# A change to a kernel

A Trainium2 kernel in raw Bass for eight cores. Each change is traced through the code before it is run; then its result is given, and at the end why.

## The inputs

From the reference program:

~~~python
kernel_name = 'mk_conv_seq_d1_conv_nhwc64_785c9d'
~~~

The reference program's inputs, by name, type and shape, before any split over the cores:

~~~text
x: float32 [2, 256, 64, 64]
L0_conv_spiral_eye: float32 [4096, 4096]
L0_conv_despiral_eye: float32 [4096, 4096]
L0_conv_despiral_r_eye: float32 [4096, 4096]
L0_conv_ln_gamma: float32 [256]
L0_conv_ln_beta: float32 [256]
L0_conv_m1_in_proj: float32 [256, 1024]
L0_conv_m1_conv_w: float32 [512, 4]
L0_conv_m1_conv_b: float32 [512]
L0_conv_m1_x_proj: float32 [512, 48]
L0_conv_m1_dt_w: float32 [16, 512]
L0_conv_m1_dt_b: float32 [512]
L0_conv_m1_A_log: float32 [512, 16]
L0_conv_m1_D: float32 [512]
L0_conv_m1_out_proj: float32 [512, 256]
L0_conv_m2_in_proj: float32 [256, 1024]
L0_conv_m2_conv_w: float32 [512, 4]
L0_conv_m2_conv_b: float32 [512]
L0_conv_m2_x_proj: float32 [512, 48]
L0_conv_m2_dt_w: float32 [16, 512]
L0_conv_m2_dt_b: float32 [512]
L0_conv_m2_A_log: float32 [512, 16]
L0_conv_m2_D: float32 [512]
L0_conv_m2_out_proj: float32 [512, 256]
L0_conv_conv_w: float32 [256, 512]
L0_conv_conv_b: float32 [256]
~~~

## The kernel

This version passes the check below. Parts that the changes do not touch are left out, as marked.

~~~python
from contextlib import ExitStack
import concourse.bass as bass
from concourse import mybir
F32 = mybir.dt.float32
BF16 = mybir.dt.bfloat16
I32 = mybir.dt.int32
ALU = mybir.AluOpType
ACT = mybir.ActivationFunctionType
CORES = 8
P = 128
BATCH, DIM, L = 2, 256, 4096
DIRS = 2
SHARES = CORES // BATCH
LO = L // SHARES
DIN, DS, DTR, TAPS = 512, 16, 16, 4
T = 512
NCH = L // T
KD = DIM // P
KI = DIN // P
# ... lines 20 to 22 left out
UNITS = DIRS * NCH
# ... lines 24 to 28 left out
W = 2 * DS
LAG = 2
RING = 5
BC_RING = 4
EYE_RING = 4
X_RING = 4
STEPS = {0: [("x2", 2)], 1: [("x3", 2)], 3: [("t0", -1), ("t1", -1), ("t2", -1), ("t3", -1)], 4: [("c0", 2)],
         5: [("c1", 2)], 6: [("d0", 1), ("d1", 1)], 7: [("d2", 1), ("d3", 1)], 8: [("c2", 2)], 9: [("c3", 2)],
# ... lines 37 to 56 stand in the diff
class Carve:
    def __init__(self, arena):
        self.arena, self.at = arena, 0
    def take(self, n):
        a = self.arena[:, self.at:self.at + n]
        self.at += n
        assert self.at <= self.arena.shape[1]
        return a
class Early:
    TILES = 3
    def __init__(self, arena, sem):
# ... lines 68 to 70 left out
        folds = Carve(arena[:, self.folds_at:words - L])
        self.op_t = [folds.take(KD * DIN).rearrange("p (k n) -> p k n", k=KD) for _ in range(DIRS)]
        self.cw_t = [folds.take(KD * DIM).rearrange("p (k n) -> p k n", k=KD) for _ in range(DIRS)]
        self.eyes_at = self.folds_at - self.TILES * L
# ... lines 75 to 87 stand in the diff
        return Carve(arena[:, self.free_at:self.eyes_at])
    def load_x_weights(self, queue, t, d):
        queue.dma_start(self.w_in[:, :, 0:DIN], t["in_proj"][d][:, :, 0:DIN]).then_inc(self.w_x_ld, 16)
# ... lines 91 to 100 stand in the diff
            return ctx.enter_context(nc.semaphore(name))
        def psum(name, shape):
            return ctx.enter_context(nc.psum_tensor(name, shape, F32))
        y_ps = psum("y_ps", [P, KI, T])
        da_ps = psum("da_ps", [P, 2, T])
        g_ps = psum("g_ps", [P, 2, T])
        words = 52 * 1024 - 512
# ... lines 108 to 120 stand in the diff
    iota = early.iota
    eye = c.take(EYE_RING * L).rearrange("p (i n) -> p i n", i=EYE_RING)
    copied = c.take(L // 2).bitcast(BF16)
    marked = early.eye[:, early.TILES - 1]
    mark, total, good, clipped = c.take(NT), c.take(NT), c.take(NT), c.take(NT)
    count, ones, eps = c.take(1), c.take(1), c.take(1)
    ident, rev, gb = early.ident, c.take(P), c.take(2 * KD)
# ... lines 128 to 134 left out
    iota_ld, const_ld = sem("iota_ld"), sem("const_ld")
    eye_ld = [sem(f"eye_ld{i}") for i in range(EYE_RING)]
    x_got = [sem(f"x_got{i}") for i in range(X_RING)]
    mark_done, total_done, zeroed, link_done, counted = (
        sem("mark_done"), sem("total_done"), sem("zeroed"), sem("link_done"), sem("counted"))
    clip_done, row_ready, stat_done, mv_done = sem("clip_done"), sem("row_ready"), sem("stat_done"), sem("mv_done")
    ln_done, rstd_done, xn_done = sem("ln_done"), sem("rstd_done"), sem("xn_done")
    tr_done, tr_used, xt_out = sem("tr_done"), sem("tr_used"), [sem("xt_out0"), sem("xt_out1")]
    STATS, NORM, TAKE = 2, 3, 4
    with nc.Block() as block:
        @block.sync
        def _(sp):
            sp.dma_start(iota, t["iota"].to_broadcast([P, L])).then_inc(iota_ld, 16)
            for i in range(NT):
# ... lines 149 to 151 left out
                sp.dma_start(eye[:, i % EYE_RING], t["eyes"][i]).then_inc(eye_ld[i % EYE_RING], 16)
                if i == EYE_RING:
# ... lines 154 to 167 stand in the diff
        @block.vector
        def _(dve):
            def find(i):
# ... lines 171 to 173 left out
                nc.vector.scalar_tensor_tensor(marked, eye[:, i % EYE_RING], 0.0, iota, ALU.not_equal,
                                               ALU.mult, accum_out=mark[:, i:i + 1]).then_inc(mark_done, 1)
# ... lines 176 to 189 left out
            def normalise(i):
                dve.wait_ge(rstd_done, i + 1)
                dve.wait_ge(mv_done, i + 1)
                if i >= 2:
# ... lines 194 to 200 stand in the diff
            nc.vector.memset(total, 0.0).then_inc(zeroed, 1)
            dve.wait_ge(zeroed, 4)
# ... lines 203 to 225 left out
        def _(act):
# ... lines 227 to 269 left out
        def _(pe):
# ... lines 271 to 284 left out
        def _(pool):
# ... lines 286 to 292 left out
def dense_prologue(nc, t, arena, early, y_ps, g_ps, xt_scr, perm, sem):
    c = early.free(arena)
    ident, rev, gb, eps = c.take(P), c.take(P), c.take(2 * KD), c.take(1)
# ... lines 296 to 303 left out
    const_ld, x_ld, s_ld = sem("dense_const_ld"), sem("dense_x_ld"), [sem("s_ld0"), sem("s_ld1")]
# ... lines 305 to 308 left out
    with nc.Block() as block:
        @block.sync
        def _(sp):
# ... lines 312 to 331 left out
        def _(pe):
# ... lines 333 to 358 left out
        def _(dve):
            gathered = dve.value_load(perm[0:1, 0:1], min_val=0, max_val=1)
            with dve.If(gathered == 0):
                nc.vector.memset(eps, EPS).then_inc(eps_set, 1)
                for i in range(NT):
                    dve.wait_ge(acc_done, i + 1)
                    nc.vector.bn_stats(stats[:, i % 2], y_ps[:, i % 2, 0:DIM]).then_inc(stat_done, 1)
# ... lines 366 to 371 left out
                    nc.vector.tensor_scalar(xn[:, i % 2], y_ps[:, i % 2, 0:DIM], mv[:, i % 2, 0:1],
                                            rstd[:, i % 2:i % 2 + 1], ALU.subtract, ALU.mult).then_inc(xn_done, 1)
        @block.scalar
        def _(act):
# ... lines 376 to 386 left out
            with act.If(gathered == 0):
# ... lines 388 to 390 left out
                for i in range(NT):
# ... lines 392 to 394 left out
                    nc.scalar.activation(rstd[:, i % 2:i % 2 + 1], lnv[:, i % 2:i % 2 + 1], ACT.Exp,
                                         scale=-0.5).then_inc(rstd_done, 1)
# ... lines 397 to 404 stand in the diff
    conv_w = [a[:, 0:KI * TAPS].rearrange("p (k a) -> p k a", k=KI) for a in small]
    conv_b = [a[:, KI * TAPS:KI * (TAPS + 1)] for a in small]
    dt_b = [a[:, KI * (TAPS + 1):KI * (TAPS + 2)] for a in small]
    d_skip = [a[:, KI * (TAPS + 2):KI * (TAPS + 3)] for a in small]
# ... lines 409 to 412 left out
    skip_diag = [c.take(KI * P).rearrange("p (k n) -> p k n", k=KI) for _ in range(DIRS)]
    w_out = [c.take(KI * DIM).rearrange("p (k n) -> p k n", k=KI) for _ in range(DIRS)]
    x_in = [c.take(KD * T).rearrange("p (k n) -> p k n", k=KD) for _ in range(2)]
    x_pre = c.take(KI * (T + PAD)).rearrange("p (k n) -> p k n", k=KI)
    xs = [c.take(KI * T).rearrange("p (k n) -> p k n", k=KI) for _ in range(2)]
    zs = [c.take(KI * T).rearrange("p (k n) -> p k n", k=KI)]
    dt_x = c.take(KI * T).rearrange("p (k n) -> p k n", k=KI)
    y_tok = dt_x
# ... lines 421 to 428 stand in the diff
    mark_half = c.take(2 * DIRS * NTO).rearrange("p (h i) -> p h i", h=2)
    count, ones = c.take(1), c.take(1)
    marked = u[0].rearrange("p k n -> p (k n)")
    copied = delta[1].rearrange("p k n -> p (k n)").bitcast(BF16)
    late = Carve(arena[:, early.eyes_at:])
    u.append(late.take(KI * T).rearrange("p (k n) -> p k n", k=KI))
    hb = [late.take(KI * T).rearrange("p (k n) -> p k n", k=KI) for _ in range(RING)]
    assert early.eyes_at + late.at == early.folds_at
    b_bc = [late.take(T) for _ in range(BC_RING)]
    c_bc = [late.take(T) for _ in range(BC_RING)]
    zs.append(late.take(KI * T).rearrange("p (k n) -> p k n", k=KI))
    yg = late.take(KI * T).rearrange("p (k n) -> p k n", k=KI)
    small_ld, fold_ld, eye_ld = early.small_ld, early.fold_ld, early.eye_ld
    cleared, diag_ready, a_exped, a_ready = sem("cleared"), sem("diag_ready"), sem("a_exped"), sem("a_ready")
    x_ld = [sem("xin_ld0"), sem("xin_ld1")]
# ... lines 444 to 465 stand in the diff
            for b in range(2):
                sp.dma_start(x_in[b], xt_scr[b].rearrange("p (k n) -> p k n", k=KD)).then_inc(x_ld[b], 16)
            for i in range(TILES - 1, DIRS * NTO):
                if i >= TILES:
# ... lines 470 to 494 stand in the diff
                at = INDEX[kind, n, s]
                bank = g_ps[:, at % 2]
                if at >= 2:
                    pe.wait_ge(taken, at - 1)
                if kind == "w":
# ... lines 500 to 510 stand in the diff
                        pe.wait_ge(x_ld[n % 2], 16 * (n // 2 + 1))
                        if n % NCH == 0:
                            pe.wait_ge(early.w_x_ld, 16 * (n // NCH + 1))
                    if kind == "z0":
                        pe.wait_ge(early.w_z_ld, 16 * (n // NCH + 1))
# ... lines 516 to 519 left out
                elif kind[0] == "c":
                    j = int(kind[1])
                    if kind == "c0":
                        pe.wait_ge(diag_ready, n // NCH + 1)
                    for a in range(TAPS):
                        m = nc.tensor.matmul(bank, conv_diag[:, j, a], x_pre[:, j, a:a + T],
                                             start=(a == 0), stop=(a == TAPS - 1))
                elif kind == "proj":
# ... lines 528 to 539 stand in the diff
                    if j == 0:
                        pe.wait_ge(y_out, TC * (n + 1))
                    for q in range(TC):
                        m = nc.tensor.transpose(bank[:, q * P:(q + 1) * P], y_tok[:, q, j * P:(j + 1) * P], ident)
                else:
                    i = int(kind[1])
                    if i == 0:
                        pe.wait_ge(gated, KI * (n + 1))
                    for q in range(2):
                        for k in range(KI):
                            tok = (2 * i + q) * P
                            m = nc.tensor.matmul(bank[:, q * DIM:(q + 1) * DIM], yg[:, k, tok:tok + P],
# ... lines 552 to 561 stand in the diff
                                         skip_group_check=True)
                if k == KI - 1:
                    m.then_inc(summed, 1)
            def skips(n):
                if n == 0:
                    pe.wait_ge(cleared, 1)
                    pe.wait_ge(perm_set, 1)
                for q in range(TC):
                    if n:
                        pe.wait_ge(y_out, TC * (n - 1) + q + 1)
# ... lines 572 to 578 stand in the diff
            pe.wait_ge(link_done, 5)
            nc.tensor.matmul(y_ps[0:1, 0, 0:1], ones, count, start=True, stop=True).then_inc(counted, 1)
            for n in range(UNITS):
                for s in range(DS):
# ... lines 583 to 597 left out
        def _(act):
# ... lines 599 to 610 stand in the diff
                    act.wait_ge(carried, n - n // NCH)
                if kind == "c0" and n >= 2:
                    act.wait_ge(u_ready, n - 1)
                if kind[0] == "z" and n >= 2:
                    act.wait_ge(gated, KI * (n - 2) + int(kind[1]) + 1)
                if kind == "d0" and n:
# ... lines 617 to 629 stand in the diff
                    j = int(kind[1])
                    if kind == "c3" and (n + 1) % NCH:
                        nc.scalar.activation(x_pre[:, :, 0:PAD], x_pre[:, :, T:T + PAD], ACT.Copy).then_inc(carried, 1)
                    m = nc.scalar.activation(xs[n % 2][:, j], bank, ACT.Identity, bias=conv_b[n // NCH][:, j:j + 1])
# ... lines 634 to 640 stand in the diff
                elif kind[0] == "t":
                    m = nc.scalar.activation(yg[:, int(kind[1])], bank, ACT.Copy)
                else:
# ... lines 644 to 656 stand in the diff
            def silu_x(n):
                act.wait_ge(taken, took("c3", n))
                nc.scalar.activation(xs[n % 2], xs[n % 2], ACT.Silu).then_inc(silu_x_done, 1)
            def silu_z(n):
                act.wait_ge(taken, took("z3", n))
                nc.scalar.activation(zs[n % 2], zs[n % 2], ACT.Silu).then_inc(silu_z_done, 1)
            def softplus(i, n):
                of = i % 2
                blocks = slice(of * (KI // 2), (of + 1) * (KI // 2))
                half = delta[n % 2][:, blocks]
                if i < 2:
                    act.wait_ge(taken, took(("d1", "d3")[i], n))
                if i >= 2:
                    act.wait_ge(soft, SOFTS * n + i - 1)
                if i < 2:
                    nc.scalar.activation(half, dt_x[:, blocks], ACT.Relu, scale=-1.0, bias=clip).then_inc(soft, 1)
# ... lines 673 to 676 left out
            act.wait_ge(small_ld, 16 * DIRS)
            for d in range(DIRS):
                nc.scalar.activation(a_exp[d], a_log[d], ACT.Exp).then_inc(a_exped, 1)
            act.wait_ge(cleared, 1)
            def row_sums(i):
# ... lines 682 to 684 left out
                nc.scalar.activation(copied, eye[:, i % TILES], ACT.Copy,
                                     accum_out=total[:, i:i + 1]).then_inc(total_done, 1)
            tiles = list(range(DIRS * NTO))
            for at, p in enumerate(FOLDED + FIRST_FRONT):
# ... lines 689 to 703 stand in the diff
            while tiles:
# ... lines 705 to 708 left out
            for n in range(UNITS):
                act.wait_ge(delta_ready, n + 1)
                front = n + 1 < UNITS
                for s in range(DS):
                    todo = step_products(n, s)
# ... lines 714 to 774 stand in the diff
                pool.wait_ge(res_out, 16 * NCH)
                pool.wait_ge(bu_ready, UNITS * DS)
                for i in range(NTO):
                    pool.indirect_dma_start(u[1].rearrange("p k n -> p (k n)")[:, i * DIM:(i + 1) * DIM], None, tok_scr[0:L],
                                            bass.IndirectOffsetOnAxis(ap=rows[:, NT + i:NT + i + 1], axis=0)
# ... lines 780 to 813 stand in the diff
            nc.vector.memset(total, 0.0)
            nc.vector.memset(x_pre[:, :, 0:PAD], 0.0)
            for d in range(DIRS):
                nc.vector.memset(state[d], 0.0)
# ... lines 818 to 825 stand in the diff
                nc.vector.tensor_scalar(a_neg[d].rearrange("p k s -> p (k s)"), a_exp[d], -1.0, None,
                                        ALU.mult).then_inc(a_ready, 1)
            dve.wait_ge(cleared, 1)
            def find(i):
                for half in range(2):
# ... lines 831 to 835 left out
                    nc.vector.scalar_tensor_tensor(marked, eye[:, i % TILES, cols], 0.0, iota[:, cols], ALU.not_equal,
# ... lines 837 to 845 stand in the diff
                ins.then_inc(link_done, 1)
# ... lines 847 to 851 left out
            link(nc.vector.scalar_tensor_tensor(good, mark, 2.0 * MARK, good, ALU.is_lt, ALU.mult))
            link(nc.vector.scalar_tensor_tensor(good, total, 1.0, good, ALU.is_equal, ALU.mult))
            link(nc.vector.reduce_sum(count, good, mybir.AxisListType.X))
# ... lines 855 to 900 stand in the diff
                nc.vector.tensor_tensor(yg[:, k], yg[:, k], zs[(UNITS - 1) % 2][:, k], ALU.mult).then_inc(gated, 1)
def epilogue(nc, t, arena, early, y_ps, tok_scr, rows, perm, got_ld, sem):
    c = Carve(arena)
# ... lines 904 to 910 left out
    bias_ld, res_ld, d_ld = sem("bias_ld"), sem("res_ld"), [sem(f"d_ld{i}") for i in range(NB)]
    d_used, out_ready, out_st = sem("d_used"), sem("out_ready"), sem("out_st")
    added = sem("added")
    with nc.Block() as block:
        @block.sync
        def _(sp):
            sp.dma_start(bias, t["bias"].to_broadcast([P, DIM])).then_inc(bias_ld, 16)
            gathered = sp.value_load(perm[0:1, 1:2], min_val=0, max_val=1)
            with sp.If(gathered == 0):
                for j in range(UNITS):
                    sp.dma_start(res_sb[:, j * TC:(j + 1) * TC],
                                 tok_scr[j * T:(j + 1) * T].rearrange("(q p) n -> p q n", p=P)).then_inc(res_ld, 16)
# ... lines 923 to 928 left out
        def _(pool):
# ... lines 930 to 937 left out
        def _(act):
# ... lines 939 to 943 left out
        def _(pe):
            gathered = pe.value_load(perm[0:1, 1:2], min_val=0, max_val=1)
            with pe.If(gathered == 0):
                pe.wait_ge(res_ld, 16 * UNITS)
# ... lines 948 to 958 left out
        def _(dve):
            dve.wait_ge(bias_ld, 16)
            gathered = dve.value_load(perm[0:1, 1:2], min_val=0, max_val=1)
            with dve.If(gathered == 1):
                for i in range(NTO):
                    dve.wait_ge(got_ld[i], 16 * DIRS)
# ... lines 965 to 967 left out
            with dve.Else():
                for i in range(NTO):
                    dve.wait_ge(d_used, NB * (i + 1))
                    nc.vector.tensor_tensor(out_sb[:, i], y_ps[:, i % 2, 0:DIM], bias, ALU.add).then_inc(out_ready, 1)
def kernel(**inputs):
# ... lines 973 to 975 left out
    def blocks(a):
        return a.reshape(-1, P, a.shape[-1]).transpose(1, 0, 2)
# ... lines 978 to 991 stand in the diff
            v[m + "_dt_b"].reshape(KI, P).T, v[m + "_D"].reshape(KI, P).T,
            blocks(v[m + "_A_log"]).reshape(P, -1)], 1)),
        "x_proj": both(lambda m: blocks(v[m + "_x_proj"])),
# ... lines 995 to 1024 left out
~~~

## The check

Each version is built for the chip and then run in the instruction-level simulator with its race detector on. The run must end, and the outputs must be finite and agree with the reference within bounds. A version can fail by a data race, a semaphore race, a deadlock, NaN or inf, wrong values, a read of memory that it has not written, or a refusal by the build. The simulator fills memory that was never written with NaN and refuses most reads of bytes that still belong to an earlier tile.

## Change 1, to the kernel above

~~~diff
--- before.py
+++ after.py
@@ -37,20 +37,18 @@
          10: [("z0", 1), ("z1", 1)], 11: [("z2", 1), ("z3", 1)], 13: [("o0", -1), ("o1", -1)], 14: [("proj", 2)],
          15: [("x0", 3), ("x1", 3)]}
 SILU_AFTER = 12
-GRAB = {s: (2, 1, 1, 9) if s == SILU_AFTER + 1 else (1, 1, 0, 9) for s in range(DS)}
+GRAB = (1, 1, 0, 9)
 MAKE = (2, 0, 9, 0)
-POOL_C = tuple(s for s in range(DS) if s not in (2, 3, 4, 5))
+POOL_TWO = (1, 2, 9, 10, 11, 12)
+def vector_blocks(s):
+    return KI - 2 if s in POOL_TWO else KI - 1
 def step_products(n, s):
-    ahead = n * DS + s + 2
-    broadcasts = [(kind, ahead // DS, ahead % DS) for kind in "BC" if ahead < UNITS * DS]
-    others = [(kind, n + later, None) for kind, later in STEPS.get(s, []) if 0 <= n + later < UNITS]
-    return others + broadcasts if s == SILU_AFTER + 1 else broadcasts + others
+    return [(kind, n + later, None) for kind, later in STEPS.get(s, []) if 0 <= n + later < UNITS]
 def unit_products(kinds, n):
     return [(kind + str(j), n, None) for kind in kinds for j in range(KI)]
 FOLDED = [("w", d, k) for d in range(DIRS) for k in range(KI)]
 FIRST_FRONT = (unit_products("xc", 0) + unit_products("xc", 1) + unit_products("z", 0) + [("proj", 0, None)]
-               + unit_products("d", 0) + [("B", 0, 0), ("C", 0, 0), ("B", 0, 1), ("C", 0, 1)]
-               + [("proj", 1, None), ("x0", 2, None), ("x1", 2, None)])
+               + unit_products("d", 0) + [("proj", 1, None), ("x0", 2, None), ("x1", 2, None)])
 TAIL = unit_products("t", UNITS - 1) + [("o0", UNITS - 1, None), ("o1", UNITS - 1, None)]
 PRODUCTS = FOLDED + FIRST_FRONT + [p for n in range(UNITS) for s in range(DS) for p in step_products(n, s)] + TAIL
 INDEX = {p: i for i, p in enumerate(PRODUCTS)}
@@ -75,13 +73,12 @@
         self.eye = arena[:, self.eyes_at:self.folds_at].rearrange("p (i n) -> p i n", i=self.TILES)
         c = Carve(arena)
         self.ident = c.take(P)
-        self.sel = c.take(W * P // 2).bitcast(BF16).rearrange("p (s n) -> p s n", s=W)
         self.w_in = c.take(KD * 2 * DIN).rearrange("p (k n) -> p k n", k=KD)
         self.small = [c.take(KI * (TAPS + 1 + 1 + 1 + DS)) for _ in range(DIRS)]
-        self.w_proj = c.take(KI * P).rearrange("p (k n) -> p k n", k=KI)
+        self.w_proj = c.take(KI * (W + DTR)).rearrange("p (k n) -> p k n", k=KI)
         self.w_dt = c.take(DIN)
         self.free_at = c.at
-        self.sel_ld, self.small_ld, self.fold_ld, self.w_zero = sem("sel_ld"), sem("small_ld"), sem("fold_ld"), sem("w_zero")
+        self.small_ld, self.fold_ld = sem("small_ld"), sem("fold_ld")
         self.w_x_ld, self.w_z_ld, self.w_proj_ld = sem("w_x_ld"), sem("w_z_ld"), sem("w_proj_ld")
         self.eye_ld = [sem(f"despiral_ld{i}") for i in range(self.TILES)]
     def free(self, arena):
@@ -91,10 +88,9 @@
     def load_z_weights(self, queue, t, d):
         queue.dma_start(self.w_in[:, :, DIN:], t["in_proj"][d][:, :, DIN:]).then_inc(self.w_z_ld, 16)
     def load_projections(self, queue, t, d):
-        for r in range(3):
-            queue.dma_start(self.w_proj[:, :, r * W:(r + 1) * W], t["x_proj"][d][:, :, DTR:]).then_inc(self.w_proj_ld, 16)
-        queue.dma_start(self.w_proj[:, :, 3 * W:3 * W + DTR], t["x_proj"][d][:, :, 0:DTR]).then_inc(self.w_proj_ld, 16)
-        queue.dma_start(self.w_dt[3 * W:3 * W + DTR], t["dt_w"][d]).then_inc(self.w_proj_ld, 16)
+        queue.dma_start(self.w_proj[:, :, 0:W], t["x_proj"][d][:, :, DTR:]).then_inc(self.w_proj_ld, 16)
+        queue.dma_start(self.w_proj[:, :, W:], t["x_proj"][d][:, :, 0:DTR]).then_inc(self.w_proj_ld, 16)
+        queue.dma_start(self.w_dt[W:W + DTR], t["dt_w"][d]).then_inc(self.w_proj_ld, 16)
 def build(nc, t):
     with ExitStack() as ctx:
         def sem(name):
@@ -108,13 +104,14 @@
         arena = ctx.enter_context(nc.sbuf_tensor("arena", [P, words], F32))
         xt_scr = nc.dram_tensor("xt_scr", (UNITS, P, KD * T), F32).ap()
         tok_scr = nc.dram_tensor("tok_scr", (DIRS * L, DIM), F32).ap()
+        bc_scr = nc.dram_tensor("bc_scr", (UNITS, W, T), F32).ap()
         rows = ctx.enter_context(nc.sbuf_tensor("rows", [P, NEYE], I32))
         perm = ctx.enter_context(nc.sbuf_tensor("perm", [1, 2], I32))
         early = Early(arena, sem)
         got_ld = [sem(f"got_ld{i}") for i in range(NTO)]
         find_and_gather(nc, t, arena, early, y_ps, g_ps, xt_scr, rows, perm, sem)
         dense_prologue(nc, t, arena, early, y_ps, g_ps, xt_scr, perm, sem)
-        scan_phase(nc, t, arena, early, y_ps, da_ps, g_ps, xt_scr, tok_scr, rows, perm, got_ld, sem)
+        scan_phase(nc, t, arena, early, y_ps, da_ps, g_ps, xt_scr, tok_scr, bc_scr, rows, perm, got_ld, sem)
         epilogue(nc, t, arena, early, y_ps, tok_scr, rows, perm, got_ld, sem)
 def find_and_gather(nc, t, arena, early, y_ps, g_ps, xt_scr, rows, perm, sem):
     c = early.free(arena)
@@ -154,14 +151,12 @@
                     sp.dma_start(ident, t["ident"]).then_inc(const_ld, 16)
                     sp.dma_start(rev, t["rev"]).then_inc(const_ld, 16)
                     sp.dma_start(gb, t["ln"]).then_inc(const_ld, 16)
-            sp.dma_start(early.sel[0:3 * W], t["sel"]).then_inc(early.sel_ld, 16)
             for d in range(DIRS):
                 sp.dma_start(early.small[d], t["small"][d]).then_inc(early.small_ld, 16)
                 sp.dma_start(early.op_t[d], t["out_proj"][d]).then_inc(early.fold_ld, 16)
                 sp.dma_start(early.cw_t[d], t["conv_w"][d]).then_inc(early.fold_ld, 16)
             early.load_x_weights(sp, t, 0)
             early.load_z_weights(sp, t, 0)
-            sp.wait_ge(early.w_zero, 1)
             early.load_projections(sp, t, 0)
             for i in range(early.TILES - 1):
                 sp.dma_start(early.eye[:, i], t["eyes"][NT + i]).then_inc(early.eye_ld[i], 16)
@@ -194,7 +189,6 @@
                     dve.wait_ge(tr_done, i - 1)
                 nc.vector.tensor_scalar(xn[:, i % 2], x_tok[:, i % X_RING], mv[:, i % 2, 0:1], rstd[:, i % 2:i % 2 + 1],
                                         ALU.subtract, ALU.mult).then_inc(xn_done, 1)
-            nc.vector.memset(early.w_proj, 0.0).then_inc(early.w_zero, 1)
             nc.vector.memset(eps, EPS).then_inc(zeroed, 1)
             nc.vector.memset(ones, 1.0).then_inc(zeroed, 1)
             nc.vector.memset(mark, 0.0).then_inc(zeroed, 1)
@@ -397,8 +391,8 @@
                     if i:
                         take_transposes(i - 1)
                 take_transposes(NT - 1)
-def scan_phase(nc, t, arena, early, y_ps, da_ps, g_ps, xt_scr, tok_scr, rows, perm, got_ld, sem):
-    ident, sel, w_in, small, w_proj, w_dt = early.ident, early.sel, early.w_in, early.small, early.w_proj, early.w_dt
+def scan_phase(nc, t, arena, early, y_ps, da_ps, g_ps, xt_scr, tok_scr, bc_scr, rows, perm, got_ld, sem):
+    ident, w_in, small, w_proj, w_dt = early.ident, early.w_in, early.small, early.w_proj, early.w_dt
     eye, iota, op_t, cw_t, TILES = early.eye, early.iota, early.op_t, early.cw_t, early.TILES
     c = early.free(arena)
     clip = c.take(1)
@@ -421,8 +415,6 @@
     delta = [c.take(KI * T).rearrange("p (k n) -> p k n", k=KI) for _ in range(2)]
     u = [c.take(KI * T).rearrange("p (k n) -> p k n", k=KI)]
     proj = c.take(T)
-    rest = c.take(T)
-    parts = [c.take(T // 2).bitcast(BF16) for _ in range(2)]
     res = c.take(TC * DIM).rearrange("p (q n) -> p q n", q=TC)
     state = [c.take(DS * KI).rearrange("p (s k) -> p s k", s=DS) for _ in range(DIRS)]
     mark, total, good = c.take(DIRS * NTO), c.take(DIRS * NTO), c.take(DIRS * NTO)
@@ -444,22 +436,26 @@
     mark_done, total_done, link_done = sem("despiral_marked"), sem("despiral_summed"), sem("despiral_link")
     counted, perm_set = sem("despiral_counted"), sem("perm_set")
     made, taken = sem("made"), sem("taken")
-    silu_x_done, silu_z_done, split_act, split_dve = sem("silu_x_done"), sem("silu_z_done"), sem("split_act"), sem("split_dve")
+    silu_x_done, silu_z_done = sem("silu_x_done"), sem("silu_z_done")
+    bc_out, b_ld, c_ld = sem("bc_out"), [sem(f"b_ld{i}") for i in range(BC_RING)], [sem(f"c_ld{i}") for i in range(BC_RING)]
     soft, delta_ready, u_ready = sem("soft"), sem("delta_ready"), sem("u_ready")
     bu_ready, da_ready, scanned = sem("bu_ready"), sem("da_ready"), sem("scanned")
-    saved, hc_part, hc_last, summed, gated = sem("saved"), sem("hc_part"), sem("hc_last"), sem("summed"), sem("gated")
+    saved, hc_vector, hc_pool, summed, gated = sem("saved"), sem("hc_vector"), sem("hc_pool"), sem("summed"), sem("gated")
     res_out, y_out, carried = sem("res_out"), sem("y_out"), sem("carried")
-    W_PROJ_LOADS = 16 * 5
+    W_PROJ_LOADS = 16 * 3
     SOFTS = 6
     SOFT_AT = [(7, 1), (8, 1), (9, 1), (10, 0), (10, 2), (11, 1)]
-    REST_AFTER = 13
     C_LAG = 2
     GATE_AFTER = 4
+    U_AFTER = 14
     LAST0 = NCH - 1
     def took(kind, n, s=None):
         return INDEX[kind, n, s] + 1
-    def pool_times_c(g):
-        return g // DS * len(POOL_C) + sum(s <= g % DS for s in POOL_C)
+    def in_bank(e):
+        return e % KI < vector_blocks(e // KI % DS)
+    def vector_times_c(g, k):
+        whole = sum(vector_blocks(s) for s in range(DS))
+        return g // DS * whole + sum(vector_blocks(s) for s in range(g % DS)) + min(k + 1, vector_blocks(g % DS))
     with nc.Block() as block:
         @block.sync
         def _(sp):
@@ -470,25 +466,18 @@
                     sp.wait_ge(mark_done, 2 * (i - TILES + 1))
                     sp.wait_ge(total_done, i - TILES + 1)
                 sp.dma_start(eye[:, i % TILES], t["eyes"][NT + i]).then_inc(eye_ld[i % TILES], 16)
-            sp.wait_ge(made, took("z3", 0))
-            sp.dma_start(x_in[0], xt_scr[2].rearrange("p (k n) -> p k n", k=KD)).then_inc(x_ld[0], 16)
-            for n in range(UNITS + 1):
-                if n == LAST0 - 2:
-                    sp.wait_ge(made, took("x3", LAST0))
-                    early.load_x_weights(sp, t, 1)
-                if n + 3 < UNITS:
-                    sp.wait_ge(made, took("z3", n + 1))
-                    sp.dma_start(x_in[(n + 1) % 2], xt_scr[n + 3].rearrange("p (k n) -> p k n", k=KD)
-                                 ).then_inc(x_ld[(n + 1) % 2], 16)
-                if n == LAST0 - 1:
-                    sp.wait_ge(made, took("d3", LAST0))
-                    early.load_projections(sp, t, 1)
-                    sp.wait_ge(made, took("z3", LAST0))
-                    early.load_z_weights(sp, t, 1)
-                if n:
-                    sp.wait_ge(taken, took("o1", n - 1))
-                    sp.dma_start(tok_scr[(n - 1) * T:n * T].rearrange("(q p) n -> p q n", p=P), res).then_inc(res_out, 16)
-            sp.wait_ge(res_out, 16 * UNITS)
+            for g in range(UNITS * DS):
+                n, s = divmod(g, DS)
+                if s == 0:
+                    sp.wait_ge(bc_out, 16 * (n + 1))
+                if g >= BC_RING:
+                    sp.wait_ge(bu_ready, g - BC_RING + 1)
+                sp.dma_start(b_bc[g % BC_RING], bc_scr[n, s:s + 1].to_broadcast([P, T])).then_inc(b_ld[g % BC_RING], 16)
+                if g >= BC_RING:
+                    sp.wait_ge(hc_pool, g - BC_RING + 1)
+                    sp.wait_ge(hc_vector, vector_times_c(g - BC_RING, KI))
+                sp.dma_start(c_bc[g % BC_RING], bc_scr[n, DS + s:DS + s + 1].to_broadcast([P, T])
+                             ).then_inc(c_ld[g % BC_RING], 16)
         @block.tensor
         def _(pe):
             def make(kind, n, s):
@@ -500,11 +489,6 @@
                     for i in range(KD):
                         m = nc.tensor.matmul(bank[:, 0:DIM], op_t[n][:, i, s * P:(s + 1) * P], cw_t[n][:, i],
                                              start=(i == 0), stop=(i == KD - 1))
-                elif kind in "BC":
-                    if s == 0 and kind == "B":
-                        pe.wait_ge(split_act, 3 * n + 3)
-                    row = s + (DS if kind == "C" else 0)
-                    m = nc.tensor.matmul(bank, sel[0:3 * W, row], parts[n % 2][0:3 * W], start=True, stop=True)
                 elif kind[0] in "xz":
                     j = int(kind[1])
                     if kind == "x0":
@@ -528,12 +512,13 @@
                     pe.wait_ge(silu_x_done, n + 1)
                     pe.wait_ge(early.w_proj_ld, W_PROJ_LOADS * (n // NCH + 1))
                     for k in range(KI):
-                        m = nc.tensor.matmul(bank, w_proj[:, k], xs[n % 2][:, k], start=(k == 0), stop=(k == KI - 1))
+                        m = nc.tensor.matmul(bank[0:W + DTR], w_proj[:, k], xs[n % 2][:, k],
+                                             start=(k == 0), stop=(k == KI - 1))
                 elif kind[0] == "d":
                     j = int(kind[1])
                     if j == 0:
                         pe.wait_ge(taken, took("proj", n))
-                    m = nc.tensor.matmul(bank, w_dt[3 * W:3 * W + DTR, j * P:(j + 1) * P], proj[3 * W:3 * W + DTR],
+                    m = nc.tensor.matmul(bank, w_dt[W:W + DTR, j * P:(j + 1) * P], proj[W:W + DTR],
                                          start=True, stop=True)
                 elif kind[0] == "t":
                     j = int(kind[1])
@@ -552,10 +537,10 @@
                                                  w_out[n // NCH][:, k], start=(k == 0), stop=(k == KI - 1))
                 m.then_inc(made, 1)
             def sum_state(g, k):
-                if k == 0:
-                    pe.wait_ge(hc_part, 2 * (g + 1))
-                if k == KI - 1:
-                    pe.wait_ge(hc_last, pool_times_c(g))
+                if k < vector_blocks(g % DS):
+                    pe.wait_ge(hc_vector, vector_times_c(g, k))
+                elif k == vector_blocks(g % DS):
+                    pe.wait_ge(hc_pool, g + 1)
                 for q in range(TC):
                     m = nc.tensor.matmul(y_ps[:, q, k * P:(k + 1) * P], hb[g % RING][:, k, q * P:(q + 1) * P], ident,
                                          is_transpose=True, start=False, stop=(g % DS == DS - 1),
@@ -572,7 +557,6 @@
                     for k in range(KI):
                         nc.tensor.matmul(y_ps[:, q, k * P:(k + 1) * P], xs[n % 2][:, k, q * P:(q + 1) * P],
                                          skip_diag[n // NCH][:, k], start=(k == 0), stop=False, skip_group_check=True)
-            pe.wait_ge(early.sel_ld, 16)
             pe.wait_ge(fold_ld, 16 * 2 * DIRS)
             for p in FOLDED + FIRST_FRONT:
                 make(*p)
@@ -599,12 +583,6 @@
             def take(kind, n, s):
                 at = INDEX[kind, n, s]
                 bank = g_ps[:, at % 2]
-                g = n * DS + s if kind in "BC" else None
-                if kind == "B" and g >= BC_RING:
-                    act.wait_ge(bu_ready, g - BC_RING + 1)
-                if kind == "C" and g >= BC_RING:
-                    act.wait_ge(hc_part, 2 * (g - BC_RING + 1))
-                    act.wait_ge(hc_last, pool_times_c(g - BC_RING))
                 if kind == "x0" and n == 0:
                     act.wait_ge(cleared, 1)
                 if kind == "x0" and n % NCH:
@@ -617,13 +595,11 @@
                     act.wait_ge(delta_ready, n)
                 if kind == "o0" and n:
                     act.wait_ge(res_out, 16 * n)
+                if kind == "proj" and n:
+                    act.wait_ge(bc_out, 16 * n)
                 act.wait_ge(made, at + 1)
                 if kind == "w":
                     m = nc.scalar.activation(w_out[n][:, s], bank[:, 0:DIM], ACT.Copy)
-                elif kind == "B":
-                    m = nc.scalar.activation(b_bc[g % BC_RING], bank, ACT.Copy)
-                elif kind == "C":
-                    m = nc.scalar.activation(c_bc[g % BC_RING], bank, ACT.Copy)
                 elif kind[0] == "x":
                     m = nc.scalar.activation(x_pre[:, int(kind[1]), PAD:PAD + T], bank, ACT.Copy)
                 elif kind[0] == "c":
@@ -634,7 +610,7 @@
                 elif kind[0] == "z":
                     m = nc.scalar.activation(zs[n % 2][:, int(kind[1])], bank, ACT.Copy)
                 elif kind == "proj":
-                    m = nc.scalar.activation(proj[0:3 * W + DTR], bank[0:3 * W + DTR], ACT.Copy)
+                    m = nc.scalar.activation(proj[0:W + DTR], bank[0:W + DTR], ACT.Copy)
                 elif kind[0] == "d":
                     j = int(kind[1])
                     m = nc.scalar.activation(dt_x[:, j], bank, ACT.Identity, bias=dt_b[n // NCH][:, j:j + 1])
@@ -644,13 +620,31 @@
                     i = int(kind[1])
                     m = nc.scalar.activation(res[:, 2 * i:2 * i + 2].rearrange("p q n -> p (q n)"), bank, ACT.Copy)
                 m.then_inc(taken, 1)
-            def first_part(n):
-                act.wait_ge(taken, took("proj", n))
-                nc.scalar.activation(parts[n % 2][0:3 * W], proj[0:3 * W], ACT.Copy).then_inc(split_act, 1)
-            def next_part(i, n):
-                rows = (2 - i) * W
-                act.wait_ge(split_dve, 2 * n + i + 1)
-                nc.scalar.activation(parts[n % 2][0:rows], rest[0:rows], ACT.Copy).then_inc(split_act, 1)
+            def after(kind, n, s):
+                if kind == "proj":
+                    act.wait_ge(taken, took("proj", n))
+                    act.dma_start(bc_scr[n], proj[0:W]).then_inc(bc_out, 16)
+                elif kind == "o1":
+                    act.wait_ge(taken, took("o1", n))
+                    act.dma_start(tok_scr[n * T:(n + 1) * T].rearrange("(q p) n -> p q n", p=P), res).then_inc(res_out, 16)
+                elif kind == "x3" and n == LAST0:
+                    early.load_x_weights(act, t, 1)
+                elif kind == "z3":
+                    if n + 2 < UNITS:
+                        act.dma_start(x_in[n % 2], xt_scr[n + 2].rearrange("p (k n) -> p k n", k=KD)).then_inc(x_ld[n % 2], 16)
+                    if n == LAST0:
+                        early.load_projections(act, t, 1)
+                        early.load_z_weights(act, t, 1)
+            def save(e):
+                g, k = divmod(e, KI)
+                last = da_ps[:, k % 2, T - 1:T] if in_bank(e) else hb[g % RING][:, k, T - 1:T]
+                nc.scalar.activation(state[g // (DS * NCH)][:, g % DS, k:k + 1], last, ACT.Copy).then_inc(saved, 1)
+            def wait_bank(e):
+                g, k = divmod(e, KI)
+                if in_bank(e):
+                    act.wait_ge(hc_vector, vector_times_c(g, k))
+                else:
+                    act.wait_ge(scanned, e + 1)
             def take_sums(n, q):
                 act.wait_ge(summed, (n + 1) * DS)
                 nc.scalar.activation(y_tok[:, q], y_ps[:, q], ACT.Copy).then_inc(y_out, 1)
@@ -689,15 +683,12 @@
                 if tiles and at == tiles[0] * 2 + 1:
                     row_sums(tiles.pop(0))
                 take(*p)
+                after(*p)
                 if p[0] == "z3":
                     silu_x(0)
                     silu_x(1)
                     silu_z(0)
                     nc.scalar.preload_act_table_set("natural_log_exp_and_others")
-                if p[0] == "proj":
-                    first_part(p[1])
-                    next_part(0, p[1])
-                    next_part(1, p[1])
                 if p[0] == "d3":
                     for i in range(SOFTS):
                         softplus(i, 0)
@@ -714,61 +705,75 @@
                     for k in range(KI):
                         e = (n * DS + s) * KI + k
                         if e >= 2:
-                            act.wait_ge(scanned, e - 1)
+                            wait_bank(e - 2)
+                            if in_bank(e - 2):
+                                save(e - 2)
+                                act.wait_ge(saved, e - 1)
                         nc.scalar.activation(da_ps[:, k % 2], delta[n % 2][:, k], ACT.Exp,
                                              scale=a_neg[n // NCH][:, k, s:s + 1]).then_inc(da_ready, 1)
+                        if e >= 2 and not in_bank(e - 2):
+                            save(e - 2)
                         if s == LAG and k < TC // 2 and n:
                             take_sums(n - 1, 2 * k)
                             take_sums(n - 1, 2 * k + 1)
                         if front and (s, k) in SOFT_AT:
                             softplus(SOFT_AT.index((s, k)), n + 1)
-                        for _ in range(GRAB[s][k]):
+                        for _ in range(GRAB[k]):
                             if not todo:
                                 break
                             p = todo.pop(0)
                             take(*p)
-                            if p[0] == "proj":
-                                first_part(n + 2)
-                    if n + 2 < UNITS and s == 15:
-                        next_part(0, n + 2)
-                    if 1 <= n < UNITS - 1 and s == 1:
-                        next_part(1, n + 1)
+                            after(*p)
                     if front and s == SILU_AFTER:
                         if n + 2 < UNITS:
                             silu_x(n + 2)
                         silu_z(n + 1)
                         nc.scalar.preload_act_table_set("natural_log_exp_and_others")
+            for e in range(UNITS * DS * KI - 2, UNITS * DS * KI):
+                wait_bank(e)
+                save(e)
             for q in range(TC):
                 take_sums(UNITS - 1, q)
             for p in TAIL:
                 take(*p)
+                after(*p)
+            act.wait_ge(res_out, 16 * UNITS)
         @block.gpsimd
         def _(pool):
             def times_c(g):
-                h = hb[g % RING][:, KI - 1]
-                pool.wait_ge(saved, g + 1)
-                nc.gpsimd.tensor_tensor(h, h, c_bc[g % BC_RING], ALU.mult).then_inc(hc_last, 1)
+                first = vector_blocks(g % DS)
+                h = hb[g % RING][:, first:]
+                pool.wait_ge(saved, (g + 1) * KI)
+                pool.wait_ge(c_ld[g % BC_RING], 16 * (g // BC_RING + 1))
+                nc.gpsimd.tensor_tensor(h, h, c_bc[g % BC_RING].unsqueeze(1).to_broadcast([P, KI - first, T]),
+                                        ALU.mult).then_inc(hc_pool, 1)
+            def times_step(n):
+                pool.wait_ge(silu_x_done, n + 1)
+                pool.wait_ge(delta_ready, n + 1)
+                nc.gpsimd.tensor_tensor(u[n % 2], delta[n % 2], xs[n % 2], ALU.mult).then_inc(u_ready, 1)
             def gate(n, k):
                 pool.wait_ge(taken, took(f"t{k}", n))
                 pool.wait_ge(silu_z_done, n + 1)
                 nc.gpsimd.tensor_tensor(yg[:, k], yg[:, k], zs[n % 2][:, k], ALU.mult).then_inc(gated, 1)
             pool.wait_ge(mark_done, 2 * DIRS * NTO)
+            times_step(0)
             for n in range(UNITS):
                 pool.wait_ge(u_ready, n + 1)
                 for s in range(DS):
                     g = n * DS + s
-                    pool.wait_ge(taken, took("B", n, s))
+                    pool.wait_ge(b_ld[g % BC_RING], 16 * (g // BC_RING + 1))
                     if g >= RING:
                         pool.wait_ge(summed, g - RING + 1)
                     nc.gpsimd.tensor_tensor(hb[g % RING], u[n % 2], b_bc[g % BC_RING].unsqueeze(1).to_broadcast([P, KI, T]),
                                             ALU.mult).then_inc(bu_ready, 1)
-                    if g >= C_LAG and (g - C_LAG) % DS in POOL_C:
+                    if g >= C_LAG:
                         times_c(g - C_LAG)
+                    if n + 1 < UNITS and s == U_AFTER:
+                        times_step(n + 1)
                     if n and 0 <= s - GATE_AFTER < KI:
                         gate(n - 1, s - GATE_AFTER)
             for g in range(UNITS * DS - C_LAG, UNITS * DS):
-                if g % DS in POOL_C:
-                    times_c(g)
+                times_c(g)
             pool.wait_ge(perm_set, 1)
             gathered = pool.value_load(perm[0:1, 1:2], min_val=0, max_val=1)
             with pool.If(gathered == 1):
@@ -780,34 +785,19 @@
                                             ).then_inc(got_ld[i], 16)
         @block.vector
         def _(dve):
-            def leave_rest(i, n):
-                rows = (3 - 2 * i) * W
-                dve.wait_ge(split_act, 3 * n + i + 1)
-                if i:
-                    dve.wait_ge(split_dve, 2 * n + 1)
-                nc.vector.tensor_tensor(rest[0:rows], (rest if i else proj)[0:rows], parts[n % 2][0:rows],
-                                        ALU.subtract).then_inc(split_dve, 1)
-            def step_sizes_and_u(n):
+            def step_sizes(n):
                 dve.wait_ge(soft, SOFTS * (n + 1))
                 nc.vector.tensor_tensor(delta[n % 2], delta[n % 2], dt_x, ALU.max).then_inc(delta_ready, 1)
-                dve.wait_ge(silu_x_done, n + 1)
-                dve.wait_ge(delta_ready, n + 1)
-                nc.vector.tensor_tensor(u[n % 2], delta[n % 2], xs[n % 2], ALU.mult).then_inc(u_ready, 1)
             def taps_on_diagonals(d):
                 for k in range(KI):
                     for a in range(TAPS):
                         m = nc.vector.tensor_scalar(conv_diag[:, k, a], ident, conv_w[d][:, k, a:a + 1], None, ALU.mult)
                 m.then_inc(diag_ready, 1)
-            def save(g):
-                dve.wait_ge(scanned, (g + 1) * KI)
-                nc.vector.tensor_copy(state[g // (DS * NCH)][:, g % DS], hb[g % RING][:, :, T - 1]).then_inc(saved, 1)
-            def times_c(g, part):
-                first, blocks = ((0, 2), (2, KI - 3 if g % DS in POOL_C else KI - 2))[part]
-                h = hb[g % RING][:, first:first + blocks]
-                dve.wait_ge(saved, g + 1)
-                dve.wait_ge(taken, took("C", g // DS, g % DS))
-                nc.vector.tensor_tensor(h, h, c_bc[g % BC_RING].unsqueeze(1).to_broadcast([P, blocks, T]),
-                                        ALU.mult).then_inc(hc_part, 1)
+            def times_c(g, k):
+                dve.wait_ge(c_ld[g % BC_RING], 16 * (g // BC_RING + 1))
+                dve.wait_ge(scanned, g * KI + k + 1)
+                nc.vector.tensor_tensor(hb[g % RING][:, k], da_ps[:, k % 2], c_bc[g % BC_RING],
+                                        ALU.mult).then_inc(hc_vector, 1)
             nc.vector.memset(clip, SP_CLIP)
             nc.vector.memset(ones, 1.0)
             nc.vector.memset(mark_half, 0.0)
@@ -818,8 +808,8 @@
             dve.wait_ge(small_ld, 16 * DIRS)
             for d in range(DIRS):
                 for k in range(KI):
-                    nc.vector.tensor_scalar(skip_diag[d][:, k], ident, d_skip[d][:, k:k + 1], None, ALU.mult)
-            nc.vector.memset(rest, 0.0).then_inc(cleared, 1)
+                    m = nc.vector.tensor_scalar(skip_diag[d][:, k], ident, d_skip[d][:, k:k + 1], None, ALU.mult)
+            m.then_inc(cleared, 1)
             taps_on_diagonals(0)
             dve.wait_ge(a_exped, DIRS)
             for d in range(DIRS):
@@ -837,9 +827,6 @@
                                                    ALU.mult, accum_out=mark_half[:, half, i:i + 1]).then_inc(mark_done, 1)
             for i in range(DIRS * NTO):
                 find(i)
-                if i == REST_AFTER:
-                    leave_rest(0, 0)
-                    leave_rest(1, 0)
             links = [0]
             def link(ins):
                 links[0] += 1
@@ -855,46 +842,30 @@
             for d in range(DIRS):
                 nc.vector.tensor_scalar(rows[:, NT + d * NTO:NT + (d + 1) * NTO], mark[:, d * NTO:(d + 1) * NTO],
                                         float(d * L - MARK), None, ALU.add)
-            step_sizes_and_u(0)
-            leave_rest(0, 1)
-            leave_rest(1, 1)
+            step_sizes(0)
             dve.wait_ge(counted, 1)
             nc.vector.tensor_scalar(perm[:, 1:2], y_ps[0:1, 0, 0:1], float(DIRS * LO), None,
                                     ALU.is_equal).then_inc(perm_set, 1)
             for n in range(UNITS):
                 front = n + 1 < UNITS
-                if n:
-                    dve.wait_ge(saved, n * DS)
                 for s in range(DS):
                     g = n * DS + s
-                    behind = s and not (front and s == SILU_AFTER + 1)
                     dve.wait_ge(bu_ready, g + 1)
                     for k in range(KI):
-                        if behind and k == 1:
-                            save(g - 1)
-                        if behind and k == 2:
-                            times_c(g - 1, 0)
                         dve.wait_ge(da_ready, g * KI + k + 1)
-                        nc.vector.tensor_tensor_scan(hb[g % RING][:, k], da_ps[:, k % 2], hb[g % RING][:, k],
+                        if n:
+                            dve.wait_ge(saved, (g - DS) * KI + k + 1)
+                        h = da_ps[:, k % 2] if k < vector_blocks(s) else hb[g % RING][:, k]
+                        nc.vector.tensor_tensor_scan(h, da_ps[:, k % 2], hb[g % RING][:, k],
                                                      state[n // NCH][:, s, k:k + 1], ALU.mult, ALU.add).then_inc(scanned, 1)
-                    if behind:
-                        times_c(g - 1, 1)
-                    if n + 2 < UNITS and s == 14:
-                        leave_rest(0, n + 2)
-                    if 1 <= n < UNITS - 1 and s == 0:
-                        leave_rest(1, n + 1)
+                        if k < vector_blocks(s):
+                            times_c(g, k)
                     if front and s == SILU_AFTER:
-                        save(g)
-                        times_c(g, 0)
-                        times_c(g, 1)
-                        step_sizes_and_u(n + 1)
+                        step_sizes(n + 1)
                     if n == LAST0 - 2 and s == 14:
                         dve.wait_ge(taken, took("c3", LAST0))
                         nc.vector.memset(x_pre[:, :, 0:PAD], 0.0)
                         taps_on_diagonals(1)
-                save(g)
-                times_c(g, 0)
-                times_c(g, 1)
             for k in range(KI):
                 dve.wait_ge(taken, took(f"t{k}", UNITS - 1))
                 dve.wait_ge(silu_z_done, UNITS)
@@ -978,14 +949,12 @@
     def both(f):
         return np.ascontiguousarray(np.stack([f("m1"), f("m2")]))
     v = {k[len("L0_conv_"):] if k != "x" else k: np.asarray(a) for k, a in inputs.items()}
-    bf16 = mybir.dt.np(BF16)
     shared = {
         "spiral": v["spiral_eye"].reshape(NT, P, NT, P).transpose(0, 3, 2, 1),
         "iota": (MARK + np.arange(L, dtype=np.float32))[None],
         "ln": np.concatenate([v["ln_gamma"].reshape(KD, P).T, v["ln_beta"].reshape(KD, P).T], 1),
         "ident": np.eye(P, dtype=np.float32),
         "rev": np.eye(P, dtype=np.float32)[::-1],
-        "sel": np.repeat(np.tile(np.eye(W, dtype=np.float32), (3, 1))[:, :, None], P, 2).astype(bf16),
         "in_proj": both(lambda m: blocks(v[m + "_in_proj"])),
         "small": both(lambda m: np.concatenate([
             blocks(v[m + "_conv_w"]).reshape(P, -1), v[m + "_conv_b"].reshape(KI, P).T,
~~~

### Trace

1. The hunks in order:
   - Tables: `GRAB` becomes a flat tuple, `POOL_TWO` and `vector_blocks` are new, and B/C products leave `PRODUCTS`.
   - `Early`: `sel`, `sel_ld` and `w_zero` go, and `w_proj` is KI*48 words.
   - `load_projections` makes three DMAs, and `w_dt` rows 32:48 are used.
   - `build`: new DRAM `bc_scr`.
   - `find_and_gather`: the sel load and the w_proj memset and its wait go.
   - `scan_phase`: `rest` and `parts` go. `bc_out`, `b_ld[4]`, `c_ld[4]`, `hc_vector` and `hc_pool` arrive.
   - SP broadcasts B and C rows from DRAM.
   - PE: products and `sum_state` waits.
   - ACT: `after`, `save` and `wait_bank`.
   - Pool: `times_c` on the last blocks, and `times_step`.
   - DVE: scan into `da_ps`, `times_c` per block.
   - Host: `sel` goes.

2. Projection shapes. `w_proj` has 4*48 columns. The loads fill 0:32 from columns 16:48 and 32:48 from columns 0:16, so every word is written without the memset. The matmul writes `bank[0:W + DTR]`, 48 partitions, and ACT copies the same 48. The d product uses `w_dt[32:48]` and `proj[32:48]`: both start at partition 32, K=16, a legal row tile. `W_PROJ_LOADS` = 48 equals three DMAs per direction. No unwritten byte is read.

3. `bc_out`. `after("proj")` waits `taken`, then stores `proj[0:W]` with +16. `take("proj", n)` waits `bc_out >= 16*n` before overwriting `proj`, so only one such DMA is in flight. PE reads `proj` for d(n+1) at steps 6 and 7, and proj(n+2) comes at step 14. ACT's wait on `made` puts the overwrite behind those matmuls. SP waits `bc_out >= 16*(n+1)` at s=0 before reading `bc_scr[n]`. Each unit has its own rows, so nothing in DRAM is reused.

4. B/C rings, slot g%4. At g=4, SP waits `bu_ready >= 1`, then writes `b_bc[0]`. Pool incremented that after reading unit-step 0. For c it waits `hc_pool >= 1` and `hc_vector >= vector_times_c(0, 4)` = min(5, 3) = 3, all of step 0. At g=5, `vector_times_c(1, 4)` = 3 + 2 = 5, since s=1 is in `POOL_TWO`. At the last, g=255, the waits concern g=251. Can two DMAs share `c_ld[i]` in flight? The later one follows `hc_pool`, whose producer waited the earlier full 16. `b_ld` is the same through `bu_ready`. Each wait has one meeting increment.

5. Where do `b_bc` and `c_bc` lie? In `late`, from `folds_at`, over `op_t`/`cw_t`. SP's first write follows `bc_out >= 16`, hence proj(0) taken, hence all FOLDED matmuls made. `hb` and `u[1]` lie over the eye tiles: 2048 + 5*2048 = 12288 = 3*4096. Pool's first `hb` write follows `mark_done` and `delta_ready >= 1`. `step_sizes(0)` stands after the links that read `total`, so ACT's row sums should be finished; the wait for `total_done` is in left-out lines. `u[0]` is `marked`, and the `mark_done` wait precedes `times_step(0)`.

6. DVE's scan. `h = da_ps[:, k % 2]` for k below `vector_blocks(s)`: inputs are one PSUM tensor and one SBUF tensor, with fp32 output. The Trainium skill's PSUM page permits one PSUM tensor input and requires 4-byte writes, so this is legal. `times_c` reads one PSUM tensor and `c_bc` after waiting `scanned >= g*KI+k+1`, which covers the same-engine read-after-write. Its output overwrites `hb[:, k]`, whose scan read is also behind that wait. GpSimd touches only `hb`, `c_bc`, `u`, `delta`, `xs`, `yg` and `zs`, none in PSUM.

7. PSUM bank safety between ACT and DVE. Take g=1, k=2, e=6. ACT handles e-2=4, (1,0), in bank. It waits `hc_vector >= vector_times_c(1,0)` = 4, which is DVE's last touch of bank 0. Then come `save(4)`, `saved >= 5`, and the Exp into bank 0. For e-2=6, (1,2) is not in bank: ACT waits `scanned >= 7`, writes Exp, then saves from `hb[1][:, 2, T-1]`. Pool multiplies that block only after `saved >= 8`. The last two elements, 1022 and 1023, are handled by the closing loop, bringing `saved` to 1024. No collision pair is left.

8. State. DVE at unit n waits `saved >= (g-16)*4+k+1` before reading the carried column, exactly one previous-unit save. ACT overwrites that column only after the scan that read it. At n=8 `state[1]` is still zero from the memset. The initial memsets precede `cleared`, now on the last skip_diag instruction of the FIFO engine, which DVE waits on before its scans.

9. `sum_state`. With `vector_blocks`=2: k=0 and 1 wait `hc_vector`, k=2 waits `hc_pool >= g+1`, and k=3 is covered. With 3: k=3 waits `hc_pool`. Pool's next `hb` write to the slot waits `summed >= g-4`, the slot's step g-5 fully transposed.

10. `times_step` moved to Pool. `times_step(n+1)` at s=14 waits `silu_x_done >= n+2` and `delta_ready >= n+2`. Is `delta[(n+1)%2]` overwritten by softplus(n+1) while Pool reads it for u(n-1)? c0(n+2) at s=4 waits `u_ready >= n+1`. For n=14 that product is absent, but c0(15) in unit 13 had waited `u_ready >= 14`, which covers u(13). The `xs` reuse is guarded by the same wait. `u[(n+1)%2]` was last read by Pool's own unit n-1, and Pool's wait `delta_ready >= n+2` covers those reads, since DVE raises it behind its `bu_ready` waits of unit n.

11. Loads moved to ACT. z3(0) is made, then `x_in[0]` is loaded with unit 2; x0(2) waits `x_ld[0] >= 32`. In a middle unit n, z3(n+1) at s=11 loads unit n+3, and x0(n+3) at s=15 uses it. Direction 1: x3(7) falls at unit 5, s=1, before x0(8) at s=15. After z3(7) at unit 6, s=11, proj(7) and d3(7) are already made, so `w_proj` is free, and proj(8) waits 96. `res` is stored after `taken` o1, and o0 waits `res_out >= 16*n`. The end waits 256.

12. Deadlock. Pool at step g does bu(g), then `times_c(g-2)`. The latter needs `saved` for g-2, reached at ACT's (g-1, k=1). bu(g) needs `summed` through g-5, which needs Pool step g-3. SP's c(g) needs `times_c(g-4)`, at Pool step g-2, whose b row was issued already. `take_sums(n-1)` at s=2 needs `times_c(16n-1)`, at Pool step s=1, with its saves made by ACT at s=0, k=1. Gates at s=4..7 need t products taken at s=3. `times_step(n+1)` at s=14 needs DVE's s=12 work and softplus up to s=11. GRAB's final 9 empties each step's list of at most four. Every dependence points backwards. PE's interleaving lines are left out, but at lag 2 they fit.

13. Space shrinks, since `sel`, `rest` and `parts` are removed. No printed line still names `sel`, `sel_ld`, `w_zero`, `hc_part`, `hc_last` or `POOL_C`. The host's left-out tensor declarations cannot be checked.

14. Weighing: no fault was found in the printed lines. The riskiest new access is ACT's read and rewrite of a `da_ps` bank that DVE now scans and multiplies in. It is closed by `act.wait_ge(hc_vector, vector_times_c(g, k))` and `act.wait_ge(saved, e - 1)`. B and C now travel as fp32, so values should not worsen. The forecast is a pass, with small doubt left to the unseen PE loop and declarations.

Verdict before the run: it passes the check (chance of passing: 86 in 100).

### Result

The version passed the check. It also gave the right result on a Trainium2 chip.

## Why change 1 passed

A near version failed with a data race:

~~~text
PsumBankConflict: PSUM bank conflict (core 0): Activation READ(da_ps) and the earlier DVE READ(da_ps) both use PSUM bank 4, partitions 0-31, and nothing orders them: the earlier instruction is DVE instruction #277 and engine Activation is only synchronized with DVE instructions through #276.
Prior Instruction I-19353 : DVE TensorTensor wait:S[scanned]>=1 out=[dt.float32@arena_set+34304:[[52736, 128], [1, 512]]] in=[dt.float32@da_ps_set:[[1024, 128], [1, 512]], dt.float32@arena_set+46592:[[52736, 128], [1, 512]]] op=AluOpType.mult  update:S[hc_vector]++1
[cut]
~~~

From that version to this one:

~~~diff
--- before.py
+++ after.py
@@ -452,4 +452,6 @@
     def took(kind, n, s=None):
         return INDEX[kind, n, s] + 1
+    def in_bank(e):
+        return e % KI < vector_blocks(e // KI % DS)
     def vector_times_c(g, k):
         whole = sum(vector_blocks(s) for s in range(DS))
@@ -636,10 +638,9 @@
             def save(e):
                 g, k = divmod(e, KI)
-                last = da_ps[:, k % 2, T - 1:T] if k < vector_blocks(g % DS) else hb[g % RING][:, k, T - 1:T]
-                act.wait_ge(scanned, e + 1)
+                last = da_ps[:, k % 2, T - 1:T] if in_bank(e) else hb[g % RING][:, k, T - 1:T]
                 nc.scalar.activation(state[g // (DS * NCH)][:, g % DS, k:k + 1], last, ACT.Copy).then_inc(saved, 1)
             def wait_bank(e):
                 g, k = divmod(e, KI)
-                if k < vector_blocks(g % DS):
+                if in_bank(e):
                     act.wait_ge(hc_vector, vector_times_c(g, k))
                 else:
@@ -706,8 +707,11 @@
                         if e >= 2:
                             wait_bank(e - 2)
+                            if in_bank(e - 2):
+                                save(e - 2)
+                                act.wait_ge(saved, e - 1)
                         nc.scalar.activation(da_ps[:, k % 2], delta[n % 2][:, k], ACT.Exp,
                                              scale=a_neg[n // NCH][:, k, s:s + 1]).then_inc(da_ready, 1)
-                        if e:
-                            save(e - 1)
+                        if e >= 2 and not in_bank(e - 2):
+                            save(e - 2)
                         if s == LAG and k < TC // 2 and n:
                             take_sums(n - 1, 2 * k)
@@ -726,5 +730,7 @@
                         silu_z(n + 1)
                         nc.scalar.preload_act_table_set("natural_log_exp_and_others")
-            save(UNITS * DS * KI - 1)
+            for e in range(UNITS * DS * KI - 2, UNITS * DS * KI):
+                wait_bank(e)
+                save(e)
             for q in range(TC):
                 take_sums(UNITS - 1, q)
~~~

The tightest place is a `da_ps` bank after the scan writes its result into it: DVE reads it again in `times_c`, and ACT must read its last column and then rewrite it. `wait_bank(e - 2)` waits `hc_vector >= vector_times_c(g, k)`, DVE's last access of that block. Only then does `save(e - 2)` read, and `act.wait_ge(saved, e - 1)` holds the next Exp behind that read.

In the near version `save` waited only `scanned >= e + 1`, and `save(e - 1)` came straight after the Exp of e. For block 0 the wait is met by the scan, while the multiply is a later DVE instruction. The message shows this pair: the TensorTensor with `wait:S[scanned]>=1` and `update:S[hc_vector]++1` is instruction #277, and ACT is synchronised only through #276, likely the scan. The ACT reader is likely `save(0)`.

Both accesses are reads. The rule comes from the Trainium skill's PSUM page, and the message applies it: two engines on one bank and quadrant collide, reads against reads included. Blocks outside the bank are saved from `hb`, so `scanned` is enough for them. The near version on a chip: not run.

The trace in hindsight. The forecast was right. Step 7 decided it: for e=6 it recounts `vector_times_c(1,0)` = 4 and `saved >= 5`, and both hold, as does the total of 1024. Step 6 is false where it says "GpSimd touches only `hb`, `c_bc`, `u`, `delta`, `xs`, `yg` and `zs`": the Pool multiply that writes `hb` also reads `b_bc`. That is SBUF too, so its point about PSUM stands. Step 5 rested on a left-out wait for `total_done`, step 12 on PE's left-out interleaving, and step 13 on left-out declarations; the checked run and the chip's right result settle those doubts for this version.

To carry over. When a scan result is moved into a PSUM bank that another engine also reads, check that each engine's read waits for the other engine's last read of that bank, not only for the write.
